# A change to a kernel

A Trainium2 kernel in Tile. Each change is traced through the code before it is run; then its result is given, and at the end why.

## The inputs

From the reference program:

~~~python
kernel_name = 'mk_flamingo_gated_d4_seqx_r4_e4d695'
~~~

The reference program's inputs, by name, type and shape:

~~~text
x: float32 [2, 1024, 256]
ctx_1024: float32 [2, 77, 256]
mask_1x1xSxS2_bk1: bool [1, 1, 1024, 77]
mask_SxS2_ik0: int32 [1024, 77]
g_xattn: float32 [4]
g_ffn: float32 [4]
L0_xattn_Wq: float32 [256, 256]
L0_xattn_bq: float32 [256]
L0_xattn_Wk: float32 [256, 256]
L0_xattn_bk: float32 [256]
L0_xattn_Wv: float32 [256, 256]
L0_xattn_bv: float32 [256]
L0_xattn_Wo: float32 [256, 256]
L0_xattn_bo: float32 [256]
L0_ffn_gate_w: float32 [8, 256]
L0_ffn_gate_b: float32 [8]
L0_ffn_w1: float32 [8, 256, 1024]
L0_ffn_b1: float32 [8, 1024]
L0_ffn_w3: float32 [8, 256, 1024]
L0_ffn_b3: float32 [8, 1024]
L0_ffn_w2: float32 [8, 512, 256]
L0_ffn_b2: float32 [8, 256]
L0_ffn_sw1: float32 [256, 1024]
L0_ffn_sb1: float32 [1024]
L0_ffn_sw3: float32 [256, 1024]
L0_ffn_sb3: float32 [1024]
L0_ffn_sw2: float32 [512, 256]
L0_ffn_sb2: float32 [256]
L1_xattn_Wq: float32 [256, 256]
L1_xattn_bq: float32 [256]
L1_xattn_Wk: float32 [256, 256]
L1_xattn_bk: float32 [256]
L1_xattn_Wv: float32 [256, 256]
L1_xattn_bv: float32 [256]
L1_ffn_Wg: float32 [256, 16]
L1_ffn_w1: float32 [16, 256, 1024]
L1_ffn_w2: float32 [16, 1024, 256]
L2_xattn_Wq: float32 [256, 256]
L2_xattn_bq: float32 [256]
L2_xattn_Wk: float32 [256, 256]
L2_xattn_bk: float32 [256]
L2_xattn_Wv: float32 [256, 256]
L2_xattn_bv: float32 [256]
L2_xattn_Wo: float32 [256, 256]
L2_xattn_bo: float32 [256]
L2_ffn_w1: float32 [1024, 256]
L2_ffn_b1: float32 [1024]
L2_ffn_w2: float32 [256, 1024]
L2_ffn_b2: float32 [256]
L3_xattn_Wq: float32 [256, 256]
L3_xattn_bq: float32 [256]
L3_xattn_Wk: float32 [256, 256]
L3_xattn_bk: float32 [256]
L3_xattn_Wv: float32 [256, 256]
L3_xattn_bv: float32 [256]
L3_xattn_Wo: float32 [256, 256]
L3_xattn_bo: float32 [256]
L3_ffn_gate_w: float32 [256, 8]
L3_ffn_gate_bias: float32 [8]
L3_ffn_w_gate: float32 [8, 256, 128]
L3_ffn_w_up: float32 [8, 256, 128]
L3_ffn_w_down: float32 [8, 128, 256]
L3_ffn_sw_gate: float32 [256, 256]
L3_ffn_sw_up: float32 [256, 256]
L3_ffn_sw_down: float32 [256, 256]
~~~

## The kernel

This version passes the check below. Parts that the changes do not touch are left out, as marked.

~~~python
from contextlib import ExitStack
import concourse.bass as bass
import concourse.tile as tile
from concourse import bass_isa, mybir
from concourse._compat import with_exitstack
from concourse.masks import make_identity
F32 = mybir.dt.float32
BF16 = mybir.dt.bfloat16
I32 = mybir.dt.int32
U8 = mybir.dt.uint8
AF = mybir.ActivationFunctionType
ALU = mybir.AluOpType
AX = mybir.AxisListType
PSUM = bass.MemoryType.PSUM
DRAM = bass.MemoryType.DRAM
P = 128
D = 256
NT = 2048
NTI = 16
NB = 4
TB = 512
NK = 77
NK1 = NK + 1
NH = 16
DH = 16
NST = 8
NEG = -3.0e38
MAGIC = 12582912.0
LN_EPS = 1e-5
Q_EPS = 1e-8
WBIG = 4096
# ... lines 32 to 37 stand in the diff
MATS = (("q", "k", "v", "o"), ("q", "k", "v"), ("q", "qs", "k", "ks", "v", "o"), ("q", "k", "v", "o"))
@with_exitstack
def flamingo_kernel(
    ctx, tc, x, ctxt, mask2, mask3, aw0, aw1, aw2, aw3, bcol, brow, rope, gatew, bcast,
    wbig0, b13, b2all, wbig1, wbig2, b1q, wbig3, out,
):
    nc = tc.nc
    V, S, G, T = nc.vector, nc.scalar, nc.gpsimd, nc.tensor
    const = ctx.enter_context(tc.tile_pool(name="const", bufs=1))
    xpool = ctx.enter_context(tc.tile_pool(name="xres", bufs=1))
    hpool = ctx.enter_context(tc.tile_pool(name="hT", bufs=1))
    wpool = ctx.enter_context(tc.tile_pool(name="wbig", bufs=3))
    apool = ctx.enter_context(tc.tile_pool(name="aw", bufs=1))
    lnp = ctx.enter_context(tc.tile_pool(name="ln", bufs=3))
    gp = ctx.enter_context(tc.tile_pool(name="gate", bufs=2))
    gs1 = ctx.enter_context(tc.tile_pool(name="gatestate", bufs=1))
    dram = ctx.enter_context(tc.tile_pool(name="dram", bufs=1, space=DRAM))
    psA = ctx.enter_context(tc.tile_pool(name="psA", bufs=4, space=PSUM))
    psB = ctx.enter_context(tc.tile_pool(name="psB", bufs=2, space=PSUM))
    def mm(name, dt=F32, cols=512):
        return psA.tile([P, cols], dt, tag="mm", name=name)
    def mm2(name):
        return psB.tile([P, 2, 512], F32, tag="mm2", name=name)
    xs = []
    def load_x(j):
        xb = xpool.tile([P, 4, D], F32, tag=f"x{j}", name=f"x{j}")
        nc.sync.dma_start(out=xb, in_=x[j * TB : (j + 1) * TB, :].rearrange("(k p) d -> p k d", p=P))
        xs.extend(xb[:, k, :] for k in range(4))
    load_x(0)
    ctx_sb = []
    for b in range(2):
        ct = const.tile([NK, D], F32, tag=f"ctx{b}", name=f"ctx{b}")
        nc.scalar.dma_start(out=ct, in_=ctxt[b * NK : (b + 1) * NK, :])
        ctx_sb.append(ct)
    aw_dram = (aw0, aw1, aw2, aw3)
    def load_attn(l):
        n = len(MATS[l])
        w = apool.tile([P, 6, 2, D], F32, tag="aw", name=f"aw{l}")
        nc.sync.dma_start(
            out=w[:, 0:n].rearrange("p n c e -> p (n c e)"), in_=aw_dram[l]
        )
        views = {m: w[:, k] for k, m in enumerate(MATS[l])}
        r = apool.tile([P, 2, D], F32, tag="arow", name=f"arow{l}")
        for k, m in enumerate("vo"):
            if f"{m}{l}" in ROW:
                at = ROW[f"{m}{l}"]
                nc.scalar.dma_start(
                    out=r[:, k], in_=brow.rearrange("o n -> (o n)")[at * D : (at + 1) * D].partition_broadcast(P)
# ... lines 86 to 94 left out
            w = wpool.tile([P, WBIG], F32, tag="wbig", name=f"wbig_{n}")
# ... lines 96 to 112 left out
    G.memset(ones, 1.0)
    nhalf = const.tile([P, NB], F32, tag="nhalf", name="nhalf")
    G.memset(nhalf, -0.5)
    headmask = const.tile([P, 8], F32, tag="headmask", name="headmask")
    G.affine_select(
# ... lines 118 to 120 left out
    G.affine_select(
# ... lines 122 to 136 left out
    G.memset(pick4[:, :, NK:NK1], 0.0)
    V.tensor_copy(pick4[:, :, 0:NK], hsel4.unsqueeze(2).to_broadcast([P, 4, NK]))
    ones2 = const.tile([NK1, 2, 2 * DH], F32, tag="ones2", name="ones2")
    G.memset(ones2, 0.0)
    last = const.tile([NK1, 1], F32, tag="last", name="last")
    G.memset(last, 1.0)
    G.affine_select(
        out=last, in_=last, compare_op=ALU.not_equal, fill=1e-30, base=-NK, pattern=[[0, 1]], channel_multiplier=1,
    )
    for i in range(2):
        V.tensor_copy(ones2[:, i, i * DH : (i + 1) * DH], last.to_broadcast([NK1, DH]))
# ... lines 148 to 156 left out
    def tables():
        nonlocal gw, b13_sb, b2_sb, b1q_sb, ones16, earlier, earlier16, pick, iota_c, tokid, tile128, rev
        nonlocal iota_p, iota_r, iota_t0, place3, within, iota_2p, tile256
# ... lines 160 to 169 left out
        G.memset(ones16, 1.0)
        earlier = const.tile([P, P], F32, tag="earlier", name="earlier")
        G.affine_select(
# ... lines 173 to 179 left out
        G.memset(pick[:, :, NK:NK1], 0.0)
        V.tensor_tensor(
            pick[:, :, 0:NK], hsel.unsqueeze(2).to_broadcast([P, NH, NK]),
            ident[:, 0:NK].unsqueeze(1).to_broadcast([P, NH, NK]), ALU.add,
        )
        def iota_f(name, shape, pattern, base, mult):
            ii = scratch.tile(shape, I32, tag=name + "_i", name=name + "_i")
            G.iota(ii, pattern=pattern, base=base, channel_multiplier=mult)
# ... lines 188 to 192 left out
        tile128 = iota_f("tile128", [P, NTI], [[P, NTI]], 0, 0)
        rev = iota_f("rev", [P, 16], [[-1, 16]], 16, 0)
        iota_p = iota_f("iota_p", [P, 1], [[0, 1]], 0, 1)
# ... lines 196 to 202 left out
        iota_t0 = pairs_of("iota_t0", NF0, NH0)
        place3 = iota_f("place3", [P, NQ0], [[P, NQ0]], 0, 1)
        within = const.tile([P, 16, NTI], F32, tag="within", name="within")
        G.memset(within, 1.0)
        G.memset(within[:, :, 0:1], 0.0)
        iota_2p = const.tile([P, 2], F32, tag="iota_2p", name="iota_2p")
        for k in range(2):
            V.tensor_scalar(iota_2p[:, k : k + 1], iota_p, 2.0, float(k), ALU.mult, ALU.add)
        tile256 = const.tile([P, NTI], F32, tag="tile256", name="tile256")
        V.tensor_scalar(tile256, tile128, 2.0, float(Y0), ALU.mult, ALU.add)
        for l, src, dt in ((2, mask2.bitcast(U8), U8), (3, mask3, I32)):
# ... lines 214 to 220 left out
            left = const.tile([P, NST], F32, tag=f"left{l}", name=f"left{l}")
            V.tensor_reduce(left, add, AX.X, ALU.min)
            V.tensor_scalar(left, left, -1.0, 1.0, ALU.mult, ALU.add)
            V.tensor_scalar(add, add, NEG, None, ALU.mult)
            mskp[l] = (add, left)
        scratch.release()
    gw = b13_sb = b2_sb = b1q_sb = ones16 = earlier = earlier16 = pick = iota_c = tokid = tile128 = rev = None
    iota_p = iota_r = iota_t0 = place3 = within = iota_2p = tile256 = None
    def layernorm(j, tagp, hT, each=None):
# ... lines 230 to 237 left out
        G.tensor_tensor(rs, ve, nhalf, ALU.pow)
        pts = [mm(f"hTp_{tagp}_{j}_{dc}") for dc in range(2)]
        for k in range(4):
# ... lines 241 to 244 left out
            if each is not None:
# ... lines 246 to 252 left out
    def bcl(ap, n):
        return ap.unsqueeze(2).to_broadcast([ap.shape[0], ap.shape[1], n])
    def bcm(ap, n):
        return ap.unsqueeze(1).to_broadcast([ap.shape[0], n, ap.shape[1]])
    def first_max(vals, n, oh, nm, pool=gp):
# ... lines 258 to 264 left out
        V.tensor_tensor(oh, s, bcl(m, n), ALU.is_equal)
    def two_max(vals, n, sel, nm, first=None, second=None, pool=gp):
        nb = vals.shape[1]
        a = pool.tile([P, nb, n], F32, tag=f"tm_a{nb}_{n}", name=f"tm_a_{nm}") if first is None else first
        first_max(vals, n, a, nm + "a", pool)
        rest = pool.tile([P, nb, n], F32, tag=f"tm_r{nb}_{n}", name=f"tm_r_{nm}")
        V.scalar_tensor_tensor(rest, a, NEG, vals, ALU.mult, ALU.add)
        oh = pool.tile([P, nb, n], F32, tag=f"tm_o{nb}_{n}", name=f"tm_o_{nm}") if second is None else second
        first_max(rest, n, oh, nm + "b", pool)
        V.tensor_tensor(sel, a, oh, ALU.add)
    def gate_logits(j, hT, off, n, nm, pl=None):
        pl = mm(f"lg_{nm}_{j}") if pl is None else pl
# ... lines 277 to 313 left out
    def heads_attention(l, ahead=None, behind=None):
        scale = 1.0 if l == 2 else 1.0 / 4.0
        with ExitStack() as st:
# ... lines 317 to 341 left out
            G.memset(kz[:, :, :, :, NK:NK1], 0.0)
# ... lines 343 to 347 left out
            for b in range(2):
# ... lines 349 to 356 left out
                G.memset(va, 0.0)
# ... lines 358 to 367 left out
            G.memset(madd, 0.0)
# ... lines 369 to 372 left out
                rp = wpool.tile([P, 2, NST * P], F32, tag="wbig", name="rope_sb")
# ... lines 374 to 378 left out
            def norm(j):
                if ahead is not None:
# ... lines 381 to 383 left out
                for k in range(4):
                    G.tensor_tensor(xs[4 * j + k], xs[4 * j + k], w["bo"], ALU.add)
# ... lines 386 to 497 left out
            def has(step, j, *rest):
                if 0 <= j < NB:
                    step(j, *rest)
# ... lines 501 to 511 left out
            for j in range(NB):
# ... lines 513 to 528 left out
                if behind is not None:
                    has(behind, j - 1)
            combine(NB - 1, 1)
            finish(NB - 1)
            if behind is not None:
                behind(NB - 1)
# ... lines 535 to 578 left out
            prs[j], dens[j] = pr, den
        def turned(j):
            pp = mm(f"pp{l}_{j}")
            for k in range(4):
                T.transpose(pp[:NK, k * P : (k + 1) * P], prs[j][:, k, :], ident)
            prs[j] = ap3.tile([NK, TB], F32, tag="pT", name=f"pT{l}_{j}", bufs=2)
            S.copy(prs[j], pp[:NK, :])
        def outputs(j):
            for k in range(4):
                i = 4 * j + k
                if k % 2 == 0:
                    po = mm(f"o{l}_{i}")
                half = po[:, (k % 2) * D : (k % 2 + 1) * D]
                T.matmul(half, lhsT=prs[j][:, k * P : (k + 1) * P], rhs=vs[j // 2], start=True, stop=True)
                V.scalar_tensor_tensor(xs[i], half, dens[j][:, k : k + 1], xs[i], ALU.mult, ALU.add)
        return norm, queries, scores, turned, outputs
    def route(nm, pool, pool2, oh, nf, nh, per, low, high):
        nti = oh[0].shape[1]
        n8i = 8 * nti
        def small(tag, shape, dt=F32):
            return pool.tile(shape, dt, tag=f"r_{tag}", name=f"r_{tag}_{nm}")
        sel = small("sel", [P, nti, 8])
        V.tensor_tensor(sel, oh[0], oh[1], ALU.add)
        sv = sel.rearrange("p i e -> p e i")
        pc = mm(f"r_cnt_{nm}")
        T.matmul(pc[:, 0:n8i], lhsT=earlier, rhs=sv, start=True, stop=True)
        pt = mm(f"r_tot_{nm}")
        T.matmul(pt[:, 0:n8i], lhsT=ones, rhs=sv, start=True, stop=True)
        tot = small("tot", [P, 8, nti])
        totf = tot.rearrange("p e i -> p (e i)")
        V.tensor_copy(totf, pt[:, 0:n8i])
        run = small("run", [P, 8, nti])
        V.tensor_tensor_scan(
            run.rearrange("p e i -> p (e i)"), within[:, 0:8].rearrange("p e i -> p (e i)"), totf, 0.0, ALU.mult, ALU.add
        )
        cmp = small("c8", [P, 8, 8])
        n8 = small("n8", [P, 8])
        both, pair, odd, uptop, uptoo = (small(t, [P, 8]) for t in ("both", "pair", "odd", "uptop", "uptoo"))
        V.tensor_tensor(cmp, bcl(run[:, :, nti - 1], 8), bcm(iota_r, 8), ALU.is_gt)
        V.tensor_reduce(both, cmp, AX.X, ALU.add)
        V.tensor_scalar(n8, run[:, :, nti - 1], float(P), None, ALU.subtract)
        V.tensor_tensor(cmp, bcl(n8, 8), bcm(iota_r, 8), ALU.is_gt)
        V.tensor_reduce(pair, cmp, AX.X, ALU.add)
        V.tensor_tensor(odd, both, pair, ALU.subtract)
        V.tensor_tensor_scan(uptop, ones[:, 0:8], pair, 0.0, ALU.mult, ALU.add)
        V.tensor_tensor_scan(uptoo, ones[:, 0:8], odd, 0.0, ALU.mult, ALU.add)
# ... lines 625 to 630 stand in the diff
        V.tensor_scalar(oddat, oddat, over, 2.0 * nf, ALU.add, ALU.add)
        V.scalar_tensor_tensor(oddat, oddat, float(P), ends, ALU.mult, ALU.subtract)
        V.tensor_tensor(diff, uptop, pair, ALU.subtract)
        V.scalar_tensor_tensor(diff, diff, 2.0 * P, oddat, ALU.mult, ALU.subtract)
        nt = nf + nh
        cx = small("cx", [P, nt, 8])
        te = small("te", [P, nt])
        V.tensor_tensor(cx, bcm(uptop, nt), bcl(iota_t0, 8), ALU.is_le)
        V.tensor_reduce(te, cx, AX.X, ALU.add)
        th, thc = small("th", [P, nh]), small("thc", [P, nh])
        V.tensor_scalar(th, iota_c[:, 0:nh], over, None, ALU.subtract)
        V.tensor_tensor(cx[:, 0:nh], bcm(uptoo, nh), bcl(th, 8), ALU.is_le)
        V.tensor_reduce(thc, cx[:, 0:nh], AX.X, ALU.add)
        V.tensor_scalar(th, te[:, nf:nt], 8.0, None, ALU.is_lt)
        V.tensor_tensor(te[:, nf:nt], te[:, nf:nt], th, ALU.mult)
        V.tensor_tensor(te[:, nf:nt], te[:, nf:nt], thc, ALU.add)
        V.tensor_scalar(te, te, 7.0, float(P), ALU.min, ALU.mult)
        wrow = small("wr", [P, nt], I32)
        V.tensor_scalar(wrow, te, iota_p, None, ALU.add)
        V.tensor_tensor(run, run, tot, ALU.subtract)
        V.tensor_tensor(run, run, pc[:, 0:n8i].rearrange("p (e i) -> p e i", i=nti), ALU.add)
        V.tensor_tensor(tot, run, bcl(ends, nti), ALU.is_lt)
        V.tensor_tensor(tot, tot, bcl(diff, nti), ALU.mult)
        V.tensor_tensor(run, run, tot, ALU.add)
        V.tensor_tensor(run, run, bcl(oddat, nti), ALU.add)
        rv = run.rearrange("p e i -> p i e")
        rowf = small("rf", [P, 2, nti])
        for k in range(2):
            V.tensor_tensor(sel, oh[k], rv, ALU.mult)
            V.tensor_reduce(rowf[:, k, :], sel, AX.X, ALU.add)
        rf = rowf.rearrange("p k i -> p (k i)")
        row = small("row", [P, 2 * nti], I32)
        V.tensor_copy(row, rf)
        nn = 2 * nti
        qq, rr = small("q", [P, nn]), small("r", [P, nn])
        V.tensor_scalar(qq, rf, 1.0 / P, 0.5 / P - 0.5, ALU.mult, ALU.add)
        V.tensor_scalar(qq, qq, MAGIC, None, ALU.add)
        V.tensor_scalar(qq, qq, MAGIC, None, ALU.subtract)
        V.scalar_tensor_tensor(rr, qq, -float(P), rf, ALU.mult, ALU.add)
        nq = 2 * nf + nh
        ps = mm(f"r_slot_{nm}")
        for n in range(0, nn, per):
            grp = slice(n, n + per)
            k, i = n // nti, n % nti
            a = pool2.tile([P, per, P], BF16, tag="r_a", name=f"r_a_{nm}_{n}")
            V.tensor_tensor(a, bcm(iota_c, per), bcl(rr[:, grp], P), ALU.is_equal)
            b = pool2.tile([P, 2, per, nq], BF16, tag="r_b", name=f"r_b_{nm}_{n}")
            V.tensor_tensor(b[:, 1], bcm(iota_c[:, 0:nq], per), bcl(qq[:, grp], nq), ALU.is_equal)
            V.tensor_scalar(b[:, 0], b[:, 1], low[:, k : k + 1], None, ALU.mult)
            V.tensor_tensor(b[:, 1], b[:, 1], bcl(high[:, i : i + per], nq), ALU.mult)
            for u in range(per):
                T.matmul(
                    ps[:, 0 : 2 * nq], lhsT=a[:, u, :], rhs=b[:, :, u, :],
                    start=(n + u == 0), stop=(n + u == nn - 1),
# ... lines 685 to 691 stand in the diff
    h1_dram = dram.tile([NT, D], F32, tag="h_dram", name="h_dram")
    eo1_dram = dram.tile([NE * C, D], F32, tag="eo_dram", name="eo_dram")
    oh1 = gs1.tile([P, NTI, NE], BF16, tag="oh1", name="oh1")
    place1 = gs1.tile([P, NTI, 2, NE], BF16, tag="place1", name="place1")
    wgt1 = gs1.tile([P, NTI], F32, tag="wgt1", name="wgt1")
    row1 = gs1.tile([P, NTI], I32, tag="row1", name="row1")
    hT1 = {}
    def gate1_norm(j):
        def keep(i, h):
            nc.sync.dma_start(out=h1_dram[i * P : (i + 1) * P, :], in_=h)
        hT1[j] = new_hT(j, "f1")
        layernorm(j, "f1", hT1[j], each=keep)
    def gate1(j):
        pl = gate_logits(j, hT1[j], 8, NE, "f1")
        lg = gp.tile([P, NB, NE], F32, tag="g1l", name=f"g1l_{j}")
        V.tensor_copy(lg, pl)
        blk = slice(4 * j, 4 * j + 4)
        first_max(lg, NE, oh1[:, blk, :], f"f1_{j}")
        V.tensor_scalar(place1[:, blk, 0, :], oh1[:, blk, :], iota_p, None, ALU.mult)
        V.tensor_tensor(place1[:, blk, 1, :], oh1[:, blk, :], bcl(tile128[:, blk], NE), ALU.mult)
        m = gp.tile([P, NB], F32, tag="g1m", name=f"g1m_{j}")
        V.tensor_reduce(m, lg, AX.X, ALU.max)
        V.tensor_tensor(lg, lg, bcl(m, NE), ALU.subtract)
        S.activation(lg, lg, AF.Exp)
        V.tensor_reduce(m, lg, AX.X, ALU.add)
        V.reciprocal(wgt1[:, blk], m)
    wsh = {}
    def shared_first(n):
        wsh[n] = wpool.tile([P, 4096], F32, tag="wbig", name=f"w0s_{n}")
        nc.sync.dma_start(
            out=wsh[n], in_=wbig0[8 * P * 4096 : 9 * P * 4096].rearrange("(r f) -> r f", f=4096)
        )
    def ffn0(st1):
        h_dram = dram.tile([NT, D], F32, tag="h0_dram", name="h0_dram")
        eo_dram = dram.tile([NQ0 * P, D], F32, tag="eo0_dram", name="eo0_dram")
        with ExitStack() as st:
            f1 = st.enter_context(tc.tile_pool(name="f0a", bufs=1))
            f2 = st.enter_context(tc.tile_pool(name="f0b", bufs=2))
            f3 = st.enter_context(tc.tile_pool(name="f0c", bufs=3))
            n13 = 9 * P * 4096
            w13rows = wbig0[0:n13].rearrange("(r f) -> r f", f=4096)
            rest0 = n13 // W2
            w2rows = wbig0.rearrange("(r f) -> r f", f=W2)
            def shared_rest(n):
                w = f3.tile([P, W2], F32, tag="w02", name=f"w02s_{n}")
                nc.scalar.dma_start(out=w, in_=w2rows[rest0 + 8 * P : rest0 + 9 * P])
                wsh[n] = wsh[n], w
            shared_rest(0)
            hTs = []
            oh = [f1.tile([P, NTI, 8], F32, tag=f"oh{k}", name=f"oh0_{k}") for k in range(2)]
# ... lines 742 to 744 left out
            for j in range(NB):
                hT = new_hT(j, "f0")
                layernorm(j, "f0", hT, each=keep)
                hTs.append(hT)
                blk = slice(4 * j, 4 * j + 4)
                lg = gate_logits(j, hT, 0, 8, "f0")
# ... lines 751 to 761 left out
                two_max(bi, 8, sel, f"f0_{j}", oh[0][:, blk, :], oh[1][:, blk, :])
# ... lines 763 to 766 left out
                for k in range(2):
                    wt = gp.tile([P, NB, 8], F32, tag="g0w", name=f"g0w_{j}_{k}")
                    V.tensor_tensor(wt, comb[:, :, 0:8], oh[k][:, blk, :], ALU.mult)
                    V.tensor_reduce(wk[:, k, blk], wt, AX.X, ALU.add)
                for k in range(4):
                    pc = mm(f"cT_{j}_{k}")
                    T.transpose(pc[:9, 0:P], comb[:, k, :], ident)
                    cT = f2.tile([9, P], F32, tag="cT", name=f"cTs_{j}_{k}")
                    S.copy(cT, pc[:9, 0:P])
                    pb = mm(f"cb_{j}_{k}")
                    T.matmul(pb[:, 0:D], lhsT=cT, rhs=b2_sb, start=True, stop=True)
                    V.tensor_tensor(xs[4 * j + k], xs[4 * j + k], pb[:, 0:D], ALU.add)
            def views(w13, w2):
                return (
                    w13.rearrange("p (c w a i) -> p c w a i", c=2, w=2, a=2),
                    w2[:, 0:1024].rearrange("p (i d) -> p i d", i=4),
                    w2[:, 1024:1040].rearrange("p (w a i) -> p w a i", w=2, a=2),
                )
            def hidden(w13, bias, rhs, n, hid, nm):
                per = TB // n
                for ic in range(4):
                    if ic % per == 0:
                        g = f2.tile([P, per, n], F32, tag="ug", name=f"ug{nm}_{ic}")
                        li = f2.tile([P, per, n], F32, tag="ul", name=f"ul{nm}_{ic}")
                    if per > 1:
                        pa = mm2(f"h{nm}_{ic}")
                        both = [pa[:, a, 0 : 2 * n].rearrange("p (w t) -> p w t", w=2) for a in range(2)]
                    else:
                        both = [mm2(f"h{nm}_{ic}_{a}") for a in range(2)]
                    for a, u in enumerate((g, li)):
                        for wi in range(2):
                            for dc in range(2):
                                T.matmul(
                                    both[a][:, wi, :], lhsT=w13[:, dc, wi, a, ic * P : (ic + 1) * P], rhs=rhs(dc),
                                    start=(dc == 0), stop=(dc == 1),
                                )
                        uu = u[:, ic % per, :]
                        S.activation(uu, both[a][:, 0, :], AF.Identity, bias=bias[:, 0, a, ic : ic + 1])
                        V.scalar_tensor_tensor(
                            uu, both[a][:, 1, :], bias[:, 1, a, ic : ic + 1], uu, ALU.add, ALU.mult
                        )
                    if ic % per == per - 1:
                        part = hid[:, ic - per + 1 : ic + 1, :]
                        V.tensor_scalar(g, g, 7.0, None, ALU.min)
                        S.activation(part, g, AF.Sigmoid, scale=1.702)
                        V.tensor_scalar(li, li, -7.0, 7.0, ALU.max, ALU.min)
                        V.tensor_tensor(g, g, part, ALU.mult)
                        V.scalar_tensor_tensor(part, li, 1.0, g, ALU.add, ALU.mult)
# ... lines 815 to 821 stand in the diff
                def fetch(out, src, at):
                    G.indirect_dma_start(
                        out=out, out_offset=None, in_=src, in_offset=bass.IndirectOffsetOnAxis(ap=at, axis=0),
                    )
                xg = []
                for s, q in enumerate(pieces(t)):
                    x1 = f3.tile([P, D], F32, tag="xg0", name=f"xg0_{t}_{s}", bufs=4)
                    fetch(x1, h_dram, slot[:, q : q + 1])
                    xg.append(x1)
                w13 = wpool.tile([P, 4096], F32, tag="wbig", name=f"w0_{t}")
                fetch(w13, w13rows, wrow[:, t : t + 1])
                w2 = f3.tile([P, W2], F32, tag="w02", name=f"w02_{t}")
                fetch(w2, w2rows, wrow2[:, t : t + 1])
                loaded[t] = views(w13, w2), xg
            def turn(t):
                xgT = f2.tile([P, 2, 2 * P], F32, tag="xgT0", name=f"xgT0s_{t}")
                n = len(pieces(t)) * P
                px = mm(f"xgT0_{t}")
                pxv = px.rearrange("p (c t) -> p c t", c=2)
                for s in range(n // P):
                    for dc in range(2):
                        T.transpose(
                            pxv[:, dc, s * P : (s + 1) * P], loaded[t][1][s][:, dc * P : (dc + 1) * P], ident
                        )
                V.tensor_copy(xgT[:, :, 0:n], pxv[:, :, 0:n])
                turned[t] = xgT
            def shared(j):
                w13, w2, bias = views(*wsh[j // 2])
                hid = f2.tile([P, 4, TB], F32, tag="hid", name=f"hid_s_{j}")
                def rest():
                    for k in range(4):
                        i = 4 * j + k
                        po = mm(f"eo_s_{i}")
                        for ic in range(4):
                            T.matmul(
                                po[:, 0:D], lhsT=hid[:, ic, k * P : (k + 1) * P], rhs=w2[:, ic, :],
                                start=(ic == 0), stop=(ic == 3),
                            )
                        V.scalar_tensor_tensor(xs[i], po[:, 0:D], tg[:, 4:5], xs[i], ALU.mult, ALU.add)
                return hidden(w13, bias, lambda dc: hTs[j][:, dc, :], TB, hid, f"s_{j}"), rest
            def routed(t):
                (w13, w2, bias), _ = loaded[t]
                n = len(pieces(t)) * P
                hid = f2.tile([P, 4, 2 * P], F32, tag="hidr", name=f"hid_r_{t}")[:, :, 0:n]
                def rest():
                    po = mm(f"eo0_{t}")
                    eo = f2.tile([P, 2, D], F32, tag="eo0", name=f"eo0s_{t}")
                    for s, q in enumerate(pieces(t)):
                        for ic in range(4):
                            T.matmul(
                                po[:, s * D : (s + 1) * D], lhsT=hid[:, ic, s * P : (s + 1) * P], rhs=w2[:, ic, :],
                                start=(ic == 0), stop=(ic == 3),
                            )
                    S.copy(eo[:, 0 : n // P].rearrange("p s d -> p (s d)"), po[:, 0 : n // P * D])
                    q = pieces(t)[0]
                    nc.sync.dma_start(
# ... lines 878 to 908 stand in the diff
                        ga = lnp.tile([P, D], F32, tag="h", name=f"ga0_{i}_{k}", bufs=4)
                        G.indirect_dma_start(
                            out=ga, out_offset=None, in_=eo_dram,
                            in_offset=bass.IndirectOffsetOnAxis(ap=row[:, k * NTI + i : k * NTI + i + 1], axis=0),
                        )
                        V.scalar_tensor_tensor(xs[i], ga, wk[:, k, i : i + 1], xs[i], ALU.mult, ALU.add)
# ... lines 915 to 920 stand in the diff
            norm, queries, scores, turned1, outputs = whole_attention(1, st1)
            next(s2)
            gathered(2)
            next(s2)
            norm(0)
            gathered(3)
            next(s2)
            queries(0)
            norm(1)
            s3, rest3 = shared(3)
            next(s3)
            rest2()
            scores(0)
            queries(1)
            next(s3)
            turned1(0)
            scores(1)
            norm(2)
            next(s3)
            outputs(0)
            queries(2)
            turned1(1)
            next(s3)
            gate1_norm(0)
            scores(2)
            outputs(1)
            rest3()
        gate1(0)
        norm(3)
        turned1(2)
        gate1_norm(1)
        queries(3)
        outputs(2)
        gate1(1)
        scores(3)
        gate1_norm(2)
        turned1(3)
        gate1(2)
        outputs(3)
        gate1_norm(3)
        gate1(3)
    def combine1(j):
        for i in range(4 * j, 4 * j + 4):
            ga = lnp.tile([P, D], F32, tag="h", name=f"ga_{i}", bufs=4)
            G.indirect_dma_start(
# ... lines 966 to 969 left out
    def ffn1(meanwhile):
        with ExitStack() as st:
            f1 = st.enter_context(tc.tile_pool(name="f1a", bufs=1))
            f2 = st.enter_context(tc.tile_pool(name="f1c", bufs=2))
            f3 = st.enter_context(tc.tile_pool(name="f1b", bufs=3))
# ... lines 975 to 995 left out
            at = f1.tile([P, NTI, C], BF16, tag="atc", name="atc")
            pslot = mm("slot")
            for q in range(4):
                part = slice(4 * q, 4 * q + 4)
                V.tensor_tensor(at[:, part], bcm(iota_c, 4), bcl(loc[:, part], C), ALU.is_equal)
                for i in range(4 * q, 4 * q + 4):
                    T.matmul(
                        pslot[:, 0 : 2 * NE], lhsT=at[:, i, :], rhs=place1[:, i].rearrange("p s e -> p (s e)"),
                        start=(i == 0), stop=(i == NTI - 1),
                    )
            slotf = f1.tile([P, NE], F32, tag="slotf", name="slotf")
            V.tensor_reduce(slotf, pslot[:, 0 : 2 * NE].rearrange("p (s e) -> p e s", s=2), AX.X, ALU.add)
            slot = f1.tile([P, NE], I32, tag="slot", name="slot")
            V.tensor_copy(slot, slotf)
            xgs, xgTs, hs = {}, {}, {}
            def fetch(e):
                xgs[e] = f3.tile([P, D], F32, tag="xg", name=f"xg_{e}", bufs=4)
                G.indirect_dma_start(
# ... lines 1014 to 1016 left out
            def turn(e):
                pt = mm(f"xgT_{e}")
                for dc in range(2):
                    T.transpose(pt[:, dc * P : (dc + 1) * P], xgs[e][:, dc * P : (dc + 1) * P], ident)
                xgTs[e] = f3.tile([P, 2, C], F32, tag="xgT", name=f"xgTs_{e}")
                V.tensor_copy(xgTs[e].rearrange("p c t -> p (c t)"), pt[:, 0 : 2 * C])
            def first(e):
# ... lines 1024 to 1032 left out
                hs[e] = f2.tile([P, 2, 512], F32, tag="hh", name=f"hh_{e}")
                S.activation(hs[e][:, 0, :], ph[:, 0, :], AF.Relu)
                V.tensor_scalar(hs[e][:, 1, :], ph[:, 1, :], 0.0, None, ALU.max)
            def second(e):
# ... lines 1037 to 1043 left out
                eo = f3.tile([P, D], F32, tag="eo", name=f"eos_{e}")
# ... lines 1045 to 1057 left out
            turn(0)
            for e in range(NE):
# ... lines 1060 to 1062 left out
                if e + 1 < NE:
                    turn(e + 1)
# ... lines 1065 to 1071 left out
    def quant2():
# ... lines 1073 to 1107 left out
        q2["row"] = s2row
        q2["max"] = w2p.tile([P, NTI], F32, tag="rmax", name="rmax")
        tmp.release()
    def norm2(j):
# ... lines 1112 to 1122 left out
        G.tensor_tensor(rs, ve, nhalf, ALU.pow)
# ... lines 1124 to 1128 left out
    def ffn2(meanwhile):
        with ExitStack() as st:
            f1 = st.enter_context(tc.tile_pool(name="f2a", bufs=1))
            f2 = st.enter_context(tc.tile_pool(name="f2b", bufs=2))
            w1q, w2q = q2["w1"], q2["w2"]
            def quant_scale(mx, nm):
                al = f1.tile([P, 1], F32, tag=f"al{nm}", name=f"al{nm}")
                G.partition_all_reduce(al, mx, P, bass_isa.ReduceOp.max)
# ... lines 1137 to 1144 left out
            V.reciprocal(b2, q2["row"])
            G.tensor_tensor(b2, b2, bc[:, 24 : 24 + D], ALU.mult)
            V.tensor_scalar(q2["row"], q2["row"], tg[:, 6:7], None, ALU.mult)
            hTs = []
            for j in range(NB):
                hT = new_hT(j, "f2")
# ... lines 1151 to 1159 left out
            for p in range(2):
                xq = f1.tile([P, 2, 2, TB], BF16, tag=f"xq{p}", name=f"xq_{p}")
                for u in range(2):
                    t = f2.tile([P, 2, TB], F32, tag="t", name=f"xt_{p}_{u}")
# ... lines 1164 to 1181 left out
                            else wpool.tile([P, 4, 2 * TB], F32, tag="wbig", name=f"h2_{p}_{fc // 4}")
# ... lines 1183 to 1197 left out
            def integers(n):
                p, at = n // 4, n % 4 * 2 * P
                hq = f2.tile([P, 8, 2 * P], BF16, tag="q", name=f"hq_{n}")
                for g in range(2):
                    t = f2.tile([P, 4, 2 * P], F32, tag="t", name=f"ht_{n}_{g}")
                    V.tensor_scalar(t, hs[p, g][:, :, at : at + 2 * P], inv2, MAGIC, ALU.mult, ALU.add)
# ... lines 1204 to 1206 left out
            G.memset(less, -MAGIC)
            hqs = {0: integers(0)}
            sc2 = f1.tile([P, D], F32, tag="sc2", name="sc2")
            V.tensor_scalar(sc2, q2["row"], s_h, None, ALU.mult)
# ... lines 1211 to 1213 left out
            for i in range(NTI):
                G.tensor_tensor(xs[i], xs[i], bq2, ALU.add)
            for n in range(NTI // 2):
# ... lines 1217 to 1226 left out
                y = f2.tile([P, 2, D], F32, tag="y", name=f"y2_{n}")
# ... lines 1228 to 1235 left out
    def norm3(j):
        if not rows3:
            rows3.append(wpool.tile([P, NTI, D], F32, tag="wbig", name="h3"))
            rows3.append(wpool.tile([P, WBIG], F32, tag="wbig", name="w3sh"))
# ... lines 1240 to 1252 left out
        G.tensor_tensor(rs, ve, nhalf, ALU.pow)
# ... lines 1254 to 1260 left out
    def ffn3():
        h3, wsh = rows3
        nt = NF0 + NH0
        order = mixed(NF0, NH0)
        w3rows = wbig3[0:8].rearrange("e p f -> (e p) f")
        with ExitStack() as st:
            f1 = st.enter_context(tc.tile_pool(name="f3a", bufs=1))
            f2 = st.enter_context(tc.tile_pool(name="f3b", bufs=2))
            f3 = st.enter_context(tc.tile_pool(name="f3c", bufs=3))
            fx = st.enter_context(tc.tile_pool(name="f3d", bufs=8))
            hTs = {}
            def turned(j):
                hT = new_hT(j, "f3")
# ... lines 1274 to 1287 left out
            def gate():
                lgs = f3.tile([P, TB], F32, tag="sg", name="lgs3", bufs=4)
# ... lines 1290 to 1305 left out
                V.tensor_tensor(
                    tm.rearrange("p k (g e) -> p k g e", e=2), sf.rearrange("p k (g e) -> p k g e", e=2),
                    gsel.unsqueeze(3).to_broadcast([P, NTI, 4, 2]), ALU.mult,
                )
                sel = f1.tile([P, NTI, 8], F32, tag="g3sel", name="g3sel")
                oh = [f1.tile([P, NTI, 8], F32, tag=f"oh{k}", name=f"oh3_{k}") for k in range(2)]
                two_max(tm, 8, sel, "f3", oh[0], oh[1], pool=f1)
                return sf, sel, oh
            def weigh(sf, sel, oh):
# ... lines 1315 to 1322 left out
                for k in range(2):
                    wt = f1.tile([P, NTI, 8], F32, tag="g3w", name=f"g3w_{k}")
                    V.tensor_tensor(wt, sel, oh[k], ALU.mult)
                    V.tensor_reduce(wk[:, k], wt, AX.X, ALU.add)
                return wk
            def pieces(t):
                return range(2 * t, 2 * t + 2) if t < NF0 else range(NF0 + t, NF0 + t + 1)
# ... lines 1330 to 1333 left out
            def activated(pa, n, nm):
                sg = f3.tile([P, TB], F32, tag="sg", name=f"sg3_{nm}", bufs=4)[:, 0:n]
# ... lines 1336 to 1345 left out
            def shared(j):
                both = [views(wsh[:, u * W3 : (u + 1) * W3]) for u in range(2)]
                sgs = [hidden(w, lambda dc: hTs[j][:, dc, :], TB, f"s{j}_{u}") for u, (w, _) in enumerate(both)]
                def rest():
# ... lines 1350 to 1358 left out
                return rest
            loaded, xTs = {}, {}
            def fetch(out, src, at):
                G.indirect_dma_start(
                    out=out, out_offset=None, in_=src, in_offset=bass.IndirectOffsetOnAxis(ap=at, axis=0),
                )
            def load(t):
                xg = []
                for q in pieces(t):
                    x1 = fx.tile([P, D], F32, tag="xg", name=f"xg3_{q}", bufs=12)
                    fetch(x1, h3_dram, slot[:, q : q + 1])
                    xg.append(x1)
                w = fx.tile([P, W3], F32, tag="w3", name=f"w3_{t}")
                at = nc.sync.value_load(wrow[0:1, t : t + 1])
                nc.sync.dma_start(out=w, in_=w3rows[bass.ds(at, P), :])
                loaded[t] = views(w), xg
            def turn(t):
                n = len(pieces(t)) * P
                xT = f3.tile([P, 2, 2 * P], F32, tag="xT", name=f"xT3s_{t}")
                px = mm(f"xT3_{t}")
                pxv = px.rearrange("p (c t) -> p c t", c=2)
                for s in range(n // P):
                    for dc in range(2):
                        T.transpose(
                            pxv[:, dc, s * P : (s + 1) * P], loaded[t][1][s][:, dc * P : (dc + 1) * P], ident
                        )
                S.copy(xT[:, :, 0:n], pxv[:, :, 0:n])
                xTs[t] = xT
            def routed(t):
                (w, wd), _ = loaded[t]
                n = len(pieces(t)) * P
                sg = hidden(w, lambda dc: xTs[t][:, dc, 0:n], n, f"r{t}")
                def rest():
                    po = mm(f"eo3_{t}")
                    for s in range(n // P):
                        T.matmul(
                            po[:, s * D : (s + 1) * D], lhsT=sg[:, s * P : (s + 1) * P], rhs=wd, start=True, stop=True
                        )
                    eo = f3.tile([P, 2, D], F32, tag="eo", name=f"eo3s_{t}", bufs=4)
                    S.copy(eo[:, 0 : n // P].rearrange("p s d -> p (s d)"), po[:, 0 : n // P * D])
                    for s, q in enumerate(pieces(t)):
                        put = G.indirect_dma_start(
                            out=y3_dram, out_offset=bass.IndirectOffsetOnAxis(ap=dest[:, q : q + 1], axis=0),
                            in_=eo[:, s, :], in_offset=None,
                        )
                        tc.declare_no_dep(put.ins, group="y3", reason="rows of their own")
                        tc.add_to_no_dep_group("y3", put.ins)
                return rest
            pl = mm("lg_f3")
# ... lines 1408 to 1414 stand in the diff
            slot = f1.tile([P, NQ0], I32, tag="slot", name="slot3")
            V.tensor_scalar(tok, tok, MAGIC, None, ALU.add)
            V.tensor_scalar(slot, tok, MAGIC, None, ALU.subtract)
            free = f1.tile([P, NQ0], F32, tag="free", name="free3")
            V.tensor_scalar(free, slotf, 0.0, None, ALU.is_equal)
            V.tensor_tensor(free, free, place3, ALU.mult)
            dest = f1.tile([P, NQ0], I32, tag="dest", name="dest3")
            V.tensor_tensor(dest, slotf, free, ALU.add)
            AHEAD = 5
            late = []
            def push(rest):
                late.append(rest)
                if len(late) > 1:
                    late.pop(0)()
            for t in order[0:AHEAD]:
                load(t)
            wk = weigh(*picked)
            for j in range(3):
                push(shared(j))
            turn(order[0])
            for n, t in enumerate(order):
                push(routed(t))
                if n + 1 < nt:
                    turn(order[n + 1])
                if n + AHEAD < nt:
                    load(order[n + AHEAD])
            push(shared(3))
            late.pop(0)()
            for j in range(NB):
                y = f2.tile([P, 4, 2, D], F32, tag="y", name=f"y3_{j}")
                nc.sync.dma_start(
                    out=y.rearrange("p i k d -> p i (k d)"),
                    in_=y3_dram[Y0 + 2 * TB * j : Y0 + 2 * TB * (j + 1), :].rearrange("(i p k) d -> p i (k d)", p=P, k=2),
                )
                for k4 in range(4):
                    i = 4 * j + k4
                    for k in range(2):
                        V.scalar_tensor_tensor(xs[i], y[:, k4, k], wk[:, k, i : i + 1], xs[i], ALU.mult, ALU.add)
    def whole(steps):
        for _ in steps:
            pass
    whole(heads_attention(0, ahead=lambda j: tables() if j == 2 else shared_first(0) if j == 3 else None))
    attn_w[1] = load_attn(1)
    with ExitStack() as st1:
        ffn0(st1)
    q2["pool"] = tc.alloc_tile_pool(name="w2p", bufs=1, side="right")
# ... lines 1461 to 1467 left out
    attn3 = heads_attention(3, behind=norm3)
# ... lines 1469 to 1475 left out
def _layout(inputs):
# ... lines 1477 to 1529 left out
    rest = np.zeros((9, P, W2), w2.dtype)
    rest[:, :, 0:1024] = w2.reshape(9, 4, P, D).transpose(0, 2, 1, 3).reshape(9, P, -1)
    rest[:, :, 1024:1040] = out["b13"].reshape(P, 9, -1).transpose(1, 0, 2)
    out["wbig0"] = np.concatenate([w13.reshape(-1), rest.reshape(-1)])
# ... lines 1534 to 1549 left out
    def units(w, shared):
        u = np.concatenate([w, shared.reshape(D, 2, P).transpose(1, 0, 2)])
# ... lines 1552 to 1581 left out
~~~

## The check

Each version is built for the chip and then run in the instruction-level simulator with its race detector on. The run must end, and the outputs must be finite and agree with the reference within bounds. A version can fail by a data race, a semaphore race, a deadlock, NaN or inf, wrong values, a read of memory that it has not written, or a refusal by the build. The simulator fills memory that was never written with NaN and refuses most reads of bytes that still belong to an earlier tile. Tile gives a tile its slot at its first write; tiles of one tag take their slots in the order in which the code first writes them, while other ready work may be reordered; a deadlock over slots is found when the kernel is built.

## Change 1, to the kernel above

~~~diff
--- before.py
+++ after.py
@@ -32,6 +32,7 @@
 W3 = 768
 W2 = 1152
 NQ0, NF0, NH0 = 39, 15, 9
+NO0 = 5
 Y0 = 5120
 COL = {"q0": 0, "k0": 1, "q1": 2, "k1": 3, "q2": 4, "qs2": 5, "k2": 6, "ks2": 7, "q3": 8, "k3": 9}
 ROW = {"v0": 0, "o0": 1, "v1": 2, "v2": 3, "o2": 4, "v3": 5, "o3": 6}
@@ -625,6 +626,8 @@
         over = small("over", [P, 1])
         V.tensor_scalar(over, uptop[:, 7:8], 2.0, -2.0 * nf, ALU.mult, ALU.add)
         V.tensor_scalar(over, over, 0.0, None, ALU.max)
+        ones_used = small("used", [P, 1], I32)
+        V.tensor_tensor(ones_used, uptoo[:, 7:8], over, ALU.add)
         ends, oddat, diff = (small(t, [P, 8]) for t in ("ends", "oddat", "diff"))
         V.tensor_scalar(ends, pair, 2.0 * P, None, ALU.mult)
         V.tensor_tensor(oddat, uptoo, odd, ALU.subtract)
@@ -685,7 +688,7 @@
                 )
         slotf = small("slotf", [P, nq])
         V.tensor_reduce(slotf, ps[:, 0 : 2 * nq].rearrange("p (s q) -> p q s", s=2), AX.X, ALU.add)
-        return row, slotf, wrow
+        return row, slotf, wrow, ones_used
     def mixed(nf, nh):
         return sorted(range(nf + nh), key=lambda t: ((t + 0.5) / nf, 0) if t < nf else ((t - nf + 0.5) / nh, 1))
     NE, C, NF = 16, 128, 8
@@ -815,7 +818,7 @@
                     yield
             loaded, turned = {}, {}
             nt = NF0 + NH0
-            order = mixed(NF0, NH0)
+            order = mixed(NF0, NO0)
             def pieces(t):
                 return range(2 * t, 2 * t + 2) if t < NF0 else range(NF0 + t, NF0 + t + 1)
             def load(t):
@@ -878,31 +881,42 @@
                         out=eo_dram[q * P : q * P + n, :].rearrange("(s p) d -> p s d", p=P), in_=eo[:, 0 : n // P]
                     )
                 return hidden(w13, bias, lambda dc: turned[t][:, dc, 0:n], n, hid, f"r_{t}"), rest
-            row, slotf, wrow = route("f0", f1, f2, oh, NF0, NH0, 2, iota_p.to_broadcast([P, 2]), tile128)
+            row, slotf, wrow, used0 = route("f0", f1, f2, oh, NF0, NH0, 2, iota_p.to_broadcast([P, 2]), tile128)
             slot = f1.tile([P, NQ0], I32, tag="slot", name="slot0")
             V.tensor_copy(slot, slotf)
             wrow2 = f1.tile([P, nt], I32, tag="wrow2", name="wrow2")
             V.tensor_scalar(wrow2, wrow, rest0, None, ALU.add)
-            jobs = [(shared, 0), (shared, 1)] + [(routed, t) for t in order]
-            left = None
-            for n, (job, arg) in enumerate(jobs):
-                if n == 0:
-                    load(order[0])
-                    load(order[1])
-                steps, rest = job(arg)
-                for ic, _ in enumerate(steps):
-                    if ic == 0 and left is not None:
-                        left()
-                    if ic == 1 and n + 1 < len(jobs) and jobs[n + 1][0] is routed:
-                        turn(jobs[n + 1][1])
-                left = rest
-                if job is routed:
-                    at = order.index(arg) + 2
-                    if at < nt:
-                        load(order[at])
-                    elif at == nt:
-                        shared_first(1)
-                        shared_rest(1)
+            def chain(jobs, order, behind=None):
+                left = None
+                for n, (job, arg) in enumerate(jobs):
+                    if n == 0:
+                        load(order[0])
+                        load(order[1])
+                        if job is routed:
+                            turn(arg)
+                    steps, rest = job(arg)
+                    for ic, _ in enumerate(steps):
+                        if ic == 0 and left is not None:
+                            left()
+                        if ic == 1 and n + 1 < len(jobs) and jobs[n + 1][0] is routed:
+                            turn(jobs[n + 1][1])
+                    left = rest
+                    if job is routed:
+                        at = order.index(arg) + 2
+                        if at < len(order):
+                            load(order[at])
+                        elif at == len(order) and behind is not None:
+                            behind()
+                return left
+            def second_load():
+                shared_first(1)
+                shared_rest(1)
+            zero = f1.tile([P, D], F32, tag="zero", name="zero0")
+            G.memset(zero, 0.0)
+            for q in range(2 * NF0 + NO0, NQ0):
+                nc.scalar.dma_start(out=eo_dram[q * P : (q + 1) * P, :], in_=zero)
+            count = nc.values_load(used0[0:1, 0:1], min_val=0, max_val=NH0)
+            left = chain([(shared, 0), (shared, 1)] + [(routed, t) for t in order], order, second_load)
             def gathered(j):
                 for i in range(4 * j, 4 * j + 4):
                     for k in range(2):
@@ -915,6 +929,10 @@
             s2, rest2 = shared(2)
             next(s2)
             left()
+            rare = range(NF0 + NO0, nt)
+            for u in range(0, nt - NF0 - NO0, 2):
+                with tc.If(count > NO0 + u):
+                    chain([(routed, t) for t in rare[u : u + 2]], rare[u : u + 2])()
             prefetch(1)
             gathered(0)
             gathered(1)
@@ -1408,7 +1426,7 @@
             for j in range(NB):
                 turned(j)
             picked = gate()
-            row, slotf, wrow = route("f3", f1, f2, picked[2], NF0, NH0, 4, iota_2p, tile256)
+            row, slotf, wrow, _ = route("f3", f1, f2, picked[2], NF0, NH0, 4, iota_2p, tile256)
             tok = f1.tile([P, NQ0], F32, tag="tok", name="tok3")
             V.tensor_scalar(tok, slotf, -float(Y0), 0.0, ALU.add, ALU.max)
             V.tensor_scalar(tok, tok, 0.5, -0.25, ALU.mult, ALU.add)
~~~

### Trace

**1. The hunks in order.**
- Constants: `NO0 = 5` beside `NF0 = 15`, `NH0 = 9`, `NQ0 = 39`.
- `route`: new I32 tile, tag `r_used`, [128,1], written by one VectorE add.
- `route` return: a fourth value.
- `ffn0`: `order = mixed(NF0, NO0)`, 20 tiles instead of 24.
- `ffn0` body: the job loop becomes `chain`; `second_load` wraps the two shared loads; new tile `zero` [128,256] F32 in `f1`; four zero DMAs into `eo_dram`; `values_load` of `used0`.
- After `left()`: two `tc.If` blocks running tiles 20..23, with tags `xg0`, `wbig`, `w02`, `xgT0`, `ug`, `ul`, `hidr`, `eo0`, `mm`, `mm2`.
- `ffn3`: the fourth return value is discarded.

**2. Is the count right?** `over` is max(0, 2·pairs − 30) when the new line reads it, because the `max` line stands just above. Odd half tiles start at `(uptoo - odd) + over + 2.0 * nf` in units of 128 rows, so occupied half slots are 0 .. over + uptoo[7] − 1, with the overflow pairs first. They are contiguous. `used` is exactly that number. The inputs are F32 and hold small integers; the output is I32, exact far below 2^24. All operands are SBUF tiles starting at partition 0. `uptoo` is written by the scan before the read. Closed.

**3. Can the count exceed `max_val=NH0` = 9?** There are 2·2048 = 4096 assignments over 8 experts. With at most 15 pairs, `over` is 0 and odd is at most 8 (one per expert). For more pairs, an expert whose remainder exceeds 128 costs a pair for at least 129 rows. The worst case of 8 remainders of 129 uses 1032 rows, leaving 3064, which is 11 whole pairs: 19 pairs, over = 8, and odd is 0. With one expert's remainder turned odd instead: 7·129 = 903, remaining 3193, 12 whole pairs, 19 pairs, over = 8, odd = 1, total 9. Two odd: 6·129 = 774, 3322 left, 12 pairs, 18 in total, over = 6, odd = 2, total 8. The bound 9 holds.

**4. Which tiles run where?** `mixed(15, 5)` sorts 0..19; halves 15..19 have `pieces(t)` = 15+t = 30..34. The rare tiles are `range(20, 24)` with pieces 35..38. `range(0, 4, 2)` gives u = 0 and 2: `count > 5` runs 20 and 21, `count > 7` runs 22 and 23. With count 6, half index 5 is tile 20, covered. Count 8 needs index 7 = tile 22, covered by the second block. Count 5 needs 15..19 only. Every occupied half slot is computed.

**5. Main chain, by hand.** jobs has 22 entries. n=0: `load(order[0])`, `load(order[1])`; job is `shared`, so no early turn. n=1: at ic 1, the next job is routed, so `turn(order[0])`. n=2: routed, index 0, at=2 < 20, load. The job of index 17 loads order[19]; index 18 gives at=20 and calls `second_load`; index 19 gives at=21, nothing. The old loop did the same with 24. The return value is the last `rest`, and `left()` later runs it. `next(s2)` and `left()` keep their order.

**6. Conditional chain, by hand.** For u=0: `order` is range(20,22). n=0 loads 20 and 21, and `turn(20)` finds `loaded[20]`. `hidden` has n=128, per=4: `ug`/`ul` [128,4,128], and `pa[:, a, 0:256]`, as for halves before. At ic 1, `turn(21)`. After it, `order.index(20) + 2` = 2 equals `len(order)` but `behind` is None. n=1: at ic 0 `left()` writes tile 20's result; at=3 does nothing. The returned `rest` is called inside the block. `.index` and slices exist on a range. Every tile read inside was also written inside, apart from constants, `h_dram`, and `slot`, `wrow`, `wrow2`, which keep widths 39 and 24. No later code reads a tile that only a taken branch wrote.

**7. Slots at the If.** Could a block need a slot whose holder is only finished after it?
- `wbig`, bufs=3: the holder with later readers is `w0s_1`, for `shared(2)` and `shared(3)`. w0_20 and w0_21 take the other two; `order[18]` and `order[19]` are finished, since `left()` precedes the If. w0_22 and w0_23 follow the readers of 20 and 21.
- `w02`, bufs=3: the same, `w02s_1` plus two.
- `xg0`, bufs=4: two per block.
- `hid` holds `hid_s_2` open, but the routed tiles use `hidr`.
- `ug`/`ul`: `next(s2)` ran ic 0; per is 1 there, so its pair is consumed before the yield.
- `mm2`, bufs=2: both tiles of ic 0 are read by then. `mm`: the last `po` is copied out in `left()`.

`prefetch(1)` comes after the blocks. No cycle over slots.

**8. Open PSUM group across the branch?** `hidden` stops at `yield` after start/stop groups dc 0..1 have closed, so no accumulation is left half done when the If begins.

**9. `eo_dram` contents.** `zero` is set by `G.memset(zero, 0.0)` before the DMAs read it. `range(35, 39)` covers 4 blocks of 128 rows, ending at row 39·128, the tensor's end. [128,256] to [128,256], both F32, so no cast on the Scalar queue. With blocks 0..34 written by the main chain, all rows are written whichever branch is taken. The If's sync DMA overwrites blocks 35..38: write after write on different queues. The Trainium skill's DMA page says that even placing both DMAs on the same queue is not a substitute for waiting on the first one's completion semaphore. Both accesses go to the same pool tile and neither is in a no-dep group, so the automatic dependency tracking places that wait. The gathers in `gathered` come after and index the same tile.

**10. The register.** `values_load(used0[0:1, 0:1])` reads partition 0; `ones` matmul totals are identical on all partitions and the scan is per partition, so the value is valid there. `earlier` enters only `pc`, not this count. The read follows the add through the tracked tile. All engines wait on route early, but route depends on nothing after that point, so this costs time and is no cycle. The comparison `count > NO0 + u` is of the form an If takes.

**11. Semaphores when a branch is skipped.** Each If is scheduled as a unit, and its waits and increments are all generated; no manual semaphore is in the change. What the builder emits on the skipped path is not printed, and nothing in the code interferes with it.

**12. Space.** `f1` grows by 1024 bytes for `zero` and one small padded tile. The pool totals include left-out parts, so no sum can be formed. The growth is small.

**13. `ffn3`.** It unpacks four values; its `r_used` tile is written and not read. Its `order` still has 24 tiles from its own `mixed(NF0, NH0)`.

**14. Weighing.** No certain fault was found. The riskiest access is the gather from `eo_dram` after a conditional write. It closes because blocks 35..38 are zeroed first and `count > NO0 + u` covers every occupied slot. What remains is the unseen space total and the handling of semaphores around the two blocks. The forecast is that it passes.

Verdict before the run: it passes the check (chance of passing: 77 in 100).

### Result

The version passed the check.

## Why change 1 passed

A near version deadlocked:

~~~text
DeadlockException: Deadlock detected!
Tile arow2_5439 (needed by I-5440, InstDMACopy from kernel.py::85) is waiting for a slot of tag 'arow' of pool 'aw' (bufs=1); all of that tag's slots are held by arow1_1196.
Tile aw2_5437 (needed by I-5438, InstDMACopy from kernel.py::77) is waiting for a slot of tag 'aw' of pool 'aw' (bufs=1); all of that tag's slots are held by aw1_1194.
Tile w0_20_4108 (needed by I-4103, BassTileConditionalBlock from kernel.py::929) is waiting for a slot of tag 'wbig' of pool 'wbig' (bufs=3); only 1 of that tag's slots is held (by w0s_1_3990), but this control-flow block can't start until as many are free as its body uses.
[cut]
~~~

From that version to this one:

~~~diff
--- before.py
+++ after.py
@@ -912,4 +912,8 @@
                 shared_first(1)
                 shared_rest(1)
+            zero = f1.tile([P, D], F32, tag="zero", name="zero0")
+            G.memset(zero, 0.0)
+            for q in range(2 * NF0 + NO0, NQ0):
+                nc.scalar.dma_start(out=eo_dram[q * P : (q + 1) * P, :], in_=zero)
             count = nc.values_load(used0[0:1, 0:1], min_val=0, max_val=NH0)
             left = chain([(shared, 0), (shared, 1)] + [(routed, t) for t in order], order, second_load)
@@ -927,6 +931,7 @@
             left()
             rare = range(NF0 + NO0, nt)
-            with tc.If(count > NO0):
-                chain([(routed, t) for t in rare], rare)()
+            for u in range(0, nt - NF0 - NO0, 2):
+                with tc.If(count > NO0 + u):
+                    chain([(routed, t) for t in rare[u : u + 2]], rare[u : u + 2])()
             prefetch(1)
             gathered(0)
~~~

The tightest place is the slots of tag `wbig` (`bufs=3`) at the conditional blocks. `second_load` runs in the main chain, so `w0s_1` already holds one slot. `shared(2)` and `shared(3)` read it; `s2` has only begun, and `shared(3)` comes after the blocks. Two slots are free.

The near version put all of `rare`, tiles 20 to 23, under one `tc.If(count > NO0)`. Its body makes four `wbig` tiles and so uses all three slots. The message names `w0_20`, says only `w0s_1` holds a slot, and gives the deciding rule: the block "can't start until as many are free as its body uses". `w0s_1` is released only after later code, and that code first writes tiles of tags the block also writes (`mm2`, `ug`, `ul`), so it stays behind the block and the wait never ends. The `arow` and `aw` lines are likely further waits behind it.

Here `for u in range(0, nt - NF0 - NO0, 2)` with `rare[u : u + 2]` gives each block two `w0_` tiles, which fit the two free slots. `w02` has the same count. Used half slots are contiguous, so `count > NO0 + u` drops no occupied tile.

The near version also lacked the `zero` writes. Its message says nothing of them, and what their absence would do is not run.

On a chip. No chip run of this version is shown, and a pass in the simulator leaves that open.

The trace in hindsight. The forecast was right. Step 7 decided it: `w0s_1` plus two tiles per block in three slots. It did not state that a block needs all its body's slots free at its start; that rule comes from the message. Step 14 ranked the `eo_dram` gather as riskiest, while the near run points to `wbig`.

Step 3 is false in its sums. "7·129 = 903, remaining 3193" omits the odd expert's own row: 904 and 3192. "6·129 = 774, 3322 left" should be 776 and 3320. Pair counts 12, totals 19 and 18, and the bound 9 stand. Three, five or seven odd experts, not tried there, also reach 9.

Steps 11 and 12 rested on unseen builder behaviour and unseen pool totals; the pass settles both for the check.

To carry over. When pool tiles are first written inside a Tile conditional block, count per tag the slots the whole body uses and compare with `bufs` minus the slots held by tiles whose readers or writers come after the block and cannot be reordered ahead of it; reuse within the body does not lower that need below `bufs`.
